# A change to a kernel

A Trainium2 kernel in raw Bass. Each change is traced through the code before it is run; then its result is given, and at the end why.

## The inputs

From the reference program:

~~~python
kernel_name = 'mk_seq_preln_d2_jaxref_r8_4417a1'
~~~

The reference program's inputs, by name, type and shape:

~~~text
L0_attn_x: float32 [2, 1024, 128]
L0_attn_ln1_g: float32 [2, 128]
L0_attn_ln1_b: float32 [2, 128]
L0_attn_ln2_g: float32 [2, 128]
L0_attn_ln2_b: float32 [2, 128]
L0_attn_wq: float32 [2, 128, 128]
L0_attn_bq: float32 [2, 128]
L0_attn_wk: float32 [2, 128, 128]
L0_attn_bk: float32 [2, 128]
L0_attn_wv: float32 [2, 128, 128]
L0_attn_bv: float32 [2, 128]
L0_attn_wo: float32 [2, 128, 128]
L0_attn_w1: float32 [2, 128, 512]
L0_attn_b1: float32 [2, 512]
L0_attn_w2: float32 [2, 512, 128]
L0_ffn_wqkv: float32 [2, 128, 1536]
L0_ffn_q_scale: float32 [2, 64]
L0_ffn_k_scale: float32 [2, 64]
L0_ffn_wo: float32 [2, 512, 128]
L0_ffn_ln_g: float32 [2, 128]
L0_ffn_ln_b: float32 [2, 128]
L0_ffn_w1: float32 [2, 128, 682]
L0_ffn_b1: float32 [2, 682]
L0_ffn_w2: float32 [2, 341, 128]
L0_ffn_b2: float32 [2, 128]
L1_attn_qkv_w: float32 [128, 384]
L1_attn_qkv_b: float32 [384]
L1_attn_rq_w: float32 [128, 32]
L1_attn_rq_b: float32 [32]
L1_attn_rkv_w: float32 [128, 64]
L1_attn_rkv_b: float32 [64]
L1_attn_rout_w: float32 [32, 128]
L1_attn_rout_b: float32 [128]
L1_attn_out_w: float32 [128, 128]
L1_attn_out_b: float32 [128]
L1_attn_gl_w: float32 [8, 1]
L1_attn_gr_w: float32 [8, 1]
L1_ffn_Wr: float32 [128, 64]
L1_ffn_br: float32 [64]
L1_ffn_Wup: float32 [64, 128, 32]
L1_ffn_bup: float32 [64, 32]
L1_ffn_Wgate: float32 [64, 128, 32]
L1_ffn_bgate: float32 [64, 32]
L1_ffn_Wdown: float32 [64, 32, 128]
L1_ffn_bdown: float32 [64, 128]
~~~

## The kernel

This version passes the check below. Parts that the changes do not touch are left out, as marked.

~~~python
from collections import namedtuple
from contextlib import ExitStack
import numpy as np
import concourse.bass as bass
from concourse import mybir
P = 128
T = 2048
SEQ = 1024
NB = T // SEQ
NT = T // P
TPS = SEQ // P
CH = 512
NCH = T // CH
# ... lines 14 to 20 left out
E = 64
EH = 32
GROUP = 64
# ... lines 24 to 36 left out
def build(nc, a, out):
    ctx = ExitStack()
    with ctx, nc.allow_non_contiguous_dma(reason="biases as columns, one element per partition"):
        uses = {}
        def sb(name, shape, dt=F32, stack=ctx):
            uses[name] = uses.get(name, 0) + 1
            return stack.enter_context(nc.sbuf_tensor(name if uses[name] == 1 else f"{name}_{uses[name]}", shape, dt))
        groups = {}
        def sems(phase, names, stack=ctx):
# ... lines 46 to 55 left out
        def chain(eng, sem, base=0):
            count = [0]
            def step(ins):
                count[0] += 1
                ins.then_inc(sem, 1)
                eng.wait_ge(sem, base + count[0])
            return step
        psb = ctx.enter_context(nc.psum_tensor("psb", [P, 8, CH], F32))
        X = sb("X", [P, T])
        H = sb("H", [P, T])
        XL = sb("XL", [P, T])
        ident = sb("ident", [P, P])
# ... lines 68 to 74 left out
        bank = [psb[:, i, :] for i in range(8)]
        def cs(c):
            return slice(c * CH, (c + 1) * CH)
# ... lines 78 to 80 left out
        def layer_norm(tag, src, dst, gain=None, bias=None, loads=None, shift=False, add=None, shifted=None, then=None, squares=None, twice=None, armed=None):
# ... lines 82 to 84 left out
            with ExitStack() as st:
# ... lines 86 to 109 left out
                with nc.Block() as block:
# ... lines 111 to 217 left out
                    def _(dve):
# ... lines 219 to 229 left out
                        def scale(c):
# ... lines 231 to 273 left out
        def full_attention(tag, QH, QL, KH, KL, V, scale, result, bias, loads):
            KB = SEQ // P
            units = [(n, h) for n in range(NT) for h in range(2)]
            NU = len(units)
# ... lines 278 to 573 left out
        def local_maxima(tag, Q, KM, masks, ends, first, MT):
            NG = 2 * NT
            g = scored, maxed, split, turned, moved, cleared = sems("maxima", "scored maxed split turned moved cleared")
            with ExitStack() as st:
                mx = sb(f"{tag}_mx", [P, NT, 4, 4], stack=st)
                parts = sb(f"{tag}_parts", [P, 2, 4, 8, 4], BF16, stack=st)
                rest = sb(f"{tag}_rest", [P, 2, 4, 4], stack=st)
# ... lines 581 to 794 left out
        lg, lb, bo = (sb(f"F_c{n}", [P, 1], stack=fst) for n in range(3))
# ... lines 796 to 840 left out
        with ExitStack() as st:
# ... lines 842 to 866 left out
            loaded, turned, kept, made = sems("start", "loaded turned kept made")
# ... lines 868 to 900 left out
            for l in range(LAYERS):
                with ExitStack() as sa:
# ... lines 903 to 911 left out
                    with ExitStack() as sc:
# ... lines 913 to 942 left out
                        def combine(dve, scale):
                            def rest(n):
# ... lines 945 to 1001 left out
                with ExitStack() as sa:
# ... lines 1003 to 1027 left out
                    def activate(act, finish):
# ... lines 1029 to 1031 left out
                        for u in range(4 * NCH):
# ... lines 1033 to 1035 left out
                            act.activation(sg[:, u % 2, :], bank[u % 4], ACT.Sigmoid, bias=bhs[:, u % 4:u % 4 + 1],
                                           scale=1.702).then_inc(sig_rdy, 1)
# ... lines 1038 to 1063 left out
        with ExitStack() as st:
            layer_norm("n3", X, H, add=H, shifted=XL)
            for l in range(LAYERS):
                with ExitStack() as sa:
# ... lines 1068 to 1074 left out
                    with ExitStack() as sc:
# ... lines 1076 to 1173 left out
                        def activate(act, exp):
                            def stage(n, o):
                                act.activation(hst[:, o, :], hs[:, ds(n * P, P)], ACT.Copy).then_inc(staged, 1)
                            def tile(n, o, first, last):
# ... lines 1178 to 1181 left out
                                act.activation(V[:, ds(n, 1), :, :].rearrange("p o h d -> p (o h d)"), bank[4], ACT.Copy).then_inc(v_kept, 1)
                                if not last:
                                    stage(n + 2, o)
                                act.wait_ge(summed, n + 1)
                                act.activation(rn[:, o, :], rn[:, o, :], ACT.Sqrt).then_inc(rooted, 1)
                            def keep(n):
                                act.wait_ge(turned, n + 1)
                                act.activation(QT[:, :, ds(n * P, P)], bank[5].rearrange("p (j n) -> p j n", n=P), ACT.Copy).then_inc(q_kept, 1)
                                act.activation(KT[:, :, ds(P + n * P, P)], bank[6].rearrange("p (j n) -> p j n", n=P), ACT.Copy).then_inc(k_kept, 1)
# ... lines 1191 to 1212 left out
                g = loaded, drawn, a_rdy, g_rdy, gelu_rdy, hid_out, sum_rdy, added, tabled = sems(
# ... lines 1214 to 1250 left out
                with ExitStack() as sa:
                    gl = sb("F_gl", [P, 2, CH], stack=sa)
                    hb = sb("F_hb", [P, 2, CH], stack=sa)
                    NJ = len(FFN_BLOCKS)
                    NU = NCH * NJ
                    def fetch(sp):
                        if more:
                            issue(sp, drawn, table_parts(l + 1))
                            sp.wait_ge(loaded, issue(sp, loaded, window_weights(l + 1)))
                        else:
                            sp.wait_ge(loaded, issue(sp, loaded, g_weights()))
# ... lines 1262 to 1276 left out
                    def multiply(pe, ready, distribute):
# ... lines 1278 to 1282 left out
                        for u in range(NU):
# ... lines 1284 to 1289 left out
                            pe.matmul(psb[0:m, 2 * (u % 2), :], F_w1[:, FFN_HID + o:FFN_HID + o + m], XL[:, cs(c)], start=True, stop=True).then_inc(g_rdy, 1)
                            pe.matmul(psb[0:m, 2 * (u % 2) + 1, :], F_w1[:, o:o + m], XL[:, cs(c)], start=True, stop=True).then_inc(a_rdy, 1)
# ... lines 1292 to 1299 left out
                    def activate(act, finish):
                        finish(0)
                        act.activation(warm[:], eps[:, 0:1], ACT.Gelu)
                        for u in range(NU):
# ... lines 1304 to 1308 left out
                            act.activation(gl[0:m, u % 2, :], psb[0:m, 2 * (u % 2), :], ACT.Gelu, bias=bag[0:m, 3 + j:4 + j]).then_inc(gelu_rdy, 1)
# ... lines 1310 to 1342 left out
        LH = 4
        LD = LH * DH
        LT = H
        with ExitStack() as st:
            with ExitStack() as sa:
# ... lines 1348 to 1353 left out
                g = loaded, qk_rdy, q_out, k_out, v_rdy, v_out, masked = sems("G1", "loaded qk_rdy q_out k_out v_rdy v_out masked", st)
                def fetch(sp):
                    sp.dma_start(bits[:].bitcast(U16), a["c_bits"]).then_inc(loaded, 16)
                    sp.wait_ge(loaded, 16)
# ... lines 1358 to 1360 left out
                def multiply(pe, ready, distribute):
                    for c in range(NCH):
                        o = 3 * (c % 2)
                        pe.wait_ge(ready, c + 1)
                        for i, out_ in enumerate((q_out, k_out)):
                            if c >= 2:
                                pe.wait_ge(out_, c - 1)
                            pe.matmul(bank[o + i], wqkv[:, i * P:(i + 1) * P], XL[:, cs(c)], start=True, stop=True).then_inc(qk_rdy, 1)
# ... lines 1369 to 1392 left out
                def activate(act, finish):
                    for c in range(NCH):
                        o = 3 * (c % 2)
                        act.wait_ge(qk_rdy, 2 * c + 1)
                        act.activation(QN[:, cs(c)], bank[o], ACT.Identity, bias=bqkv[:, 0:1]).then_inc(q_out, 1)
                        act.wait_ge(qk_rdy, 2 * c + 2)
                        act.activation(KN[:, cs(c)], bank[o + 1], ACT.Identity, bias=bqkv[:, 1:2]).then_inc(k_out, 1)
                        act.wait_ge(v_rdy, c + 1)
                        for j in range(4):
                            own = VM[:, 4 * c + j, :].rearrange("p (h n) -> p h n", h=4)[:, :, 0:P].rearrange("p h (q n) -> p h q n", q=4)[:, :, :, 0:DH]
                            act.activation(own, psb[:, o + 2, j * P:(j + 1) * P].rearrange("p (q h d) -> p h q d", q=4, h=4), ACT.Copy).then_inc(v_out, 1)
# ... lines 1404 to 1420 left out
                g = (rq_rdy, proj, rq_out, keyed, valued, wturned, wkept, composed, settled, emptied, scored, maxed, split, turned, moved, remoted,
                     rescored, exped, mixed, blanked, inverted, latent, rem_rdy, gate_rdy, gate, diff, prod, out_rdy, added) = sems(
# ... lines 1423 to 1430 left out
                rest = sb("G_lrest", [P, 2, NCH, 2, LH], stack=sa)
# ... lines 1432 to 1449 left out
                def multiply(pe, pooled, summed, closed):
                    pe.wait_ge(pooled, 3)
                    pe.wait_ge(summed, 2 * NT - 2)
# ... lines 1453 to 1462 left out
                    pe.wait_ge(summed, 2 * NT)
                    pe.transpose(psb[:, 7, 0:P], wrout[:], ident[:]).then_inc(wturned, 1)
# ... lines 1465 to 1471 left out
                    for f in range(2):
# ... lines 1473 to 1486 left out
                        last.then_inc(scored, 1)
                    for f in range(2):
                        pe.wait_ge(split, 5 * (f + 1))
# ... lines 1490 to 1493 left out
                        last.then_inc(turned, 1)
# ... lines 1495 to 1510 left out
                    for f in range(2):
                        pe.wait_ge(exped, f + 1)
# ... lines 1513 to 1521 left out
                    def remote_gate(c):
                        pe.matmul(bank[c], W23[lane(c), 0:P], LO[lane(c), :], start=False, stop=True, tile_position=(LD * c, 0),
                                  skip_group_check=True).then_inc(gate_rdy, 1)
# ... lines 1525 to 1548 left out
                def activate(act):
                    act.wait_ge(rq_rdy, 1)
                    act.activation(rq[:], bank[4], ACT.Identity, bias=brq[:, 0:1]).then_inc(rq_out, 1)
                    act.wait_ge(wturned, 1)
                    act.activation(wT[:], psb[:, 7, 0:P], ACT.Copy).then_inc(wkept, 1)
                    act.wait_ge(composed, 1)
                    act.activation(W23[:], psb[:, 7, P:3 * P], ACT.Copy)
                    act.activation(bout2[:], psb[:, 7, 3 * P + 1:3 * P + 2], ACT.Identity, bias=bout[:, 0:1])
                    act.activation(cst[:, 0:1], psb[:, 7, 3 * P:3 * P + 1], ACT.Copy).then_inc(settled, 1)
                    act.wait_ge(turned, 1)
                    act.activation(mt[:, part(0)], bank[0][:, part(0)], ACT.Copy).then_inc(moved, 1)
                    for f in range(2):
                        act.wait_ge(rescored, f + 1)
                        act.activation(pr.rearrange("p o (c f x) -> p c f o x", c=NCH, f=2)[:, :, f, :, :],
                                       psb[:, 4 * f:4 * f + 4, :].rearrange("p c (o x) -> p c o x", o=2), ACT.Exp, scale=DH ** -0.5).then_inc(exped, 1)
                    act.activation(warm[:], eps[:, 0:1], ACT.Sigmoid)
                    act.wait_ge(settled, 1)
                    for i, c in enumerate(ORDER):
                        act.wait_ge(gate_rdy, i + 1)
                        act.activation(gt[:, cs(c)], bank[c], ACT.Sigmoid, bias=cst[:, 0:1]).then_inc(gate, 1)
                def side(pool):
                    pool.memset(parts[:], 0.0).then_inc(emptied, 1)
                    pool.wait_ge(emptied, 1)
                    for f in range(2):
                        step = chain(pool, split, 5 * f)
# ... lines 1574 to 1579 left out
                        step(pool.tensor_tensor(rest[:, 0, :, :, :], m, slot[0], ALU.subtract))
                        step(pool.tensor_copy(slot[1], rest[:, 0, :, :, :]))
                        step(pool.tensor_tensor(rest[:, 1, :, :, :], rest[:, 0, :, :, :], slot[1], ALU.subtract))
                        step(pool.tensor_copy(slot[2], rest[:, 1, :, :, :]))
                def combine(dve, close):
# ... lines 1585 to 1591 left out
                    for f in range(2):
                        dve.wait_ge(scored, f + 1)
# ... lines 1594 to 1599 left out
                    dve.wait_ge(turned, 2)
# ... lines 1601 to 1651 left out
        with ExitStack() as st:
            wr = sb("M_wr", [P, E], stack=st)
            br = sb("M_br", [P, E], stack=st)
# ... lines 1655 to 1657 left out
            bu, bg = (sb(f"M_{n}", [P, 3], stack=st) for n in ("bu", "bg"))
# ... lines 1659 to 1663 left out
            def up_weights(b, o):
                return [(wu[:, o, :].rearrange("p (e h) -> p e h", h=EH), a["L1_ffn_Wup"][ds(4 * b, 4)].rearrange("e d h -> d e h")),
                        (wg[:, o, :].rearrange("p (e h) -> p e h", h=EH), a["L1_ffn_Wgate"][ds(4 * b, 4)].rearrange("e d h -> d e h")),
                        (bu[:, o:o + 1], a["L1_ffn_bup"].rearrange("e (h o) -> (e h) o", o=1)[ds(b * P, P), :]),
                        (bg[:, o:o + 1], a["L1_ffn_bgate"].rearrange("e (h o) -> (e h) o", o=1)[ds(b * P, P), :])]
# ... lines 1669 to 1674 left out
                return 16 * len(parts)
            layer_norm("n6", X, XL, loads=lambda sp, sem: issue(
                sp, sem, [(wr[:], a["L1_ffn_Wr"]), (br[:], a["L1_ffn_br"].rearrange("(o e) -> o e", o=1).broadcast_to([P, E])),
                          (qi[:], a["c_ranks"].rearrange("p (o n) -> p o n", o=2)), (tri[:], a["c_before"])] + up_weights(0, 0) + up_weights(1, 1)))
            hall = sb("M_hall", [P, EBLK * T], stack=st)
# ... lines 1680 to 1690 stand in the diff
            half_steps, p = [], 1
            while p < SEQ:
                k = p
                while k:
                    half_steps.append((p, k))
# ... lines 1696 to 1728 stand in the diff
                onesb = sb("M_onesb", [P, 1], BF16, stack=sa)
                onesf = sb("M_onesf", [P, 1], stack=sa)
                fold, carry = centres
                selr = sb("M_selr", [P, 2, P], F32R, stack=sa)
                hb = raw_gates[:, 0:2, :]
                m1 = sb("M_m1", [P, NT], stack=sa)
                G = sb("M_G", [P, NT], stack=sa)
                Gm = sb("M_Gm", [P, NT], stack=sa)
                Gc = sb("M_Gc", [P, NT], stack=sa)
                fewer = sb("M_fewer", [P, NT], stack=sa)
                picks = sb("M_picks", [P, NT], stack=sa)
                need = sb("M_need", [P, 8], stack=sa)
# ... lines 1741 to 1762 stand in the diff
                        for o in range(2):
                            sp.wait_ge(down_n, (2 * i + o - 1) * NCH)
                            issue(sp, down_load[o], down_weights(2 * i + o, o))
                    o = out.rearrange("b (n p) d -> p (b n) d", p=P)
                    for c in range(NCH):
# ... lines 1768 to 1771 left out
                        sp.dma_start(o[:, 4 * c:4 * c + 4, :], H[:, cs(c)].rearrange("p (j n) -> p j n", n=P)).then_inc(stored, 16)
                    sp.wait_ge(stored, 16 * NCH)
                @block.tensor
                def _(pe):
                    def unit(u):
                        b, c = divmod(u, NCH)
                        k = pair_bank[u]
                        if c == 0 and b >= 2:
# ... lines 1780 to 1792 stand in the diff
                            last = pe.matmul(psb[:, h, t * E:(t + 1) * E], XL[:, (h * TPS + t) * P:(h * TPS + t + 1) * P], wr[:], start=True, stop=True)
# ... lines 1794 to 1807 stand in the diff
                            last = pe.transpose(Gb[:, n * P:(n + 1) * P], Gc[:, n:n + 1].broadcast_to([P, P]), ident[:])
                        last.then_inc(spread, 1)
                    for i, m in enumerate(reversed(range(NT))):
                        pe.wait_ge(less, i + 1)
                        for n in range(m + 1, NT):
                            pe.matmul(psb[:, 3, n:n + 1], less_b[:, m % 2, n * P:(n + 1) * P], onesb[:], start=False, stop=False,
                                      skip_group_check=True)
                        pe.wait_ge(tied, i + 1)
                        pe.matmul(psb[:, 3, m:m + 1], tied_b[:, m % 2, :], onesb[:], start=(i == 0), stop=(i == NT - 1),
                                  skip_group_check=True).then_inc(counted, 1)
                        if 1 <= i <= NCH:
                            c = i - 1
                            if c:
                                pe.wait_ge(xkept, c)
                            for j in range(4):
# ... lines 1823 to 1844 stand in the diff
                        pe.wait_ge(hid, u + 1)
                        for j in range(4):
                            last = pe.matmul(psb[:, 4 + c, j * P:(j + 1) * P], hb[:, c % 2, j * P:(j + 1) * P], wd[:, o, :],
                                             start=False, stop=True, skip_group_check=True)
                        last.then_inc(down_n, 1)
                    def pair(i, first):
                        for o in range(2):
                            for c in range(NCH):
# ... lines 1853 to 1855 left out
                                if first and o == 0:
                                    pe.wait_ge(rest, c + 1)
# ... lines 1858 to 1864 left out
                                elif not (first and o == 0):
# ... lines 1866 to 1868 left out
                    def base():
                        pe.wait_ge(loaded, 16 * 6)
                        pe.wait_ge(xkept, NCH)
                        for t in range(NT):
                            if t % 4 == 0:
                                pe.wait_ge(rest, t // 4 + 1)
# ... lines 1875 to 1883 left out
                    down(EBLK * NCH - 1, NCH - 1, 1)
                @block.scalar
                def _(act):
                    def unit(u):
# ... lines 1888 to 1931 stand in the diff
                    with act.Fori(1, PAIRS) as i:
                        for o in range(2):
# ... lines 1934 to 1940 stand in the diff
                        act.activation(H[:, t * P:(t + 1) * P], psb[:, 4, t * P:(t + 1) * P], ACT.Identity,
                                       scale=rden[:, 2 * t:2 * t + 1]).then_inc(inverted, 1)
                @block.gpsimd
                def _(pool):
                    pool.memset(onesf[:], 1.0)
                    pool.memset(onesb[:], 1.0)
                    step = chain(pool, built)
                    step(pool.memset(carry[:], 0.0))
                    for r in range(2):
                        rows = slice(r * E, (r + 1) * E)
# ... lines 1951 to 1976 stand in the diff
                    for h in range(2):
                        dve.wait_ge(logit, h + 1)
                        step(dve.tensor_tensor(halves[h], psb[:, h, :].rearrange("p (t e) -> p t e", e=E),
                                               br[:, :].unsqueeze(1).broadcast_to([P, TPS, E]), ALU.add))
                        step(dve.tensor_reduce(tops[h], halves[h], AX, ALU.max))
                        dve.tensor_tensor(halves[h], halves[h], spreads[h], ALU.subtract).then_inc(shifted, 1)
                    for h in range(2):
# ... lines 1984 to 2015 stand in the diff
                    dve.tensor_reduce(G[:], ranked, AX, ALU.add).then_inc(summed, 1)
                    dve.wait_ge(summed, 1)
                    for h in range(2):
                        for o in range(2):
                            last = dve.tensor_copy(Gc[o * E:(o + 1) * E, h * TPS:(h + 1) * TPS],
# ... lines 2021 to 2028 stand in the diff
                            dve.wait_ge(spread, i // 4 + 1)
                        if i >= 2:
                            dve.wait_ge(counted, i - 1)
                        s = Gc[:, m:m + 1]
                        dve.tensor_scalar(less_b[:, m % 2, m * P:T], Gb[:, m * P:T], s, None, ALU.is_le, ALU.add, accum_out=fewer[:, m:m + 1]).then_inc(less, 1)
                        dve.scalar_tensor_tensor(out=tied_b[:, m % 2, :], in0=Gb[:, m * P:(m + 1) * P], scalar=s, in1=tri[:],
                                                 op0=ALU.is_equal, op1=ALU.mult).then_inc(tied, 1)
                    dve.wait_ge(less, NT)
                    dve.wait_ge(counted, NT)
                    step = chain(dve, rstep)
                    w1, w2, w3 = (FAB[:, i, :] for i in range(3))
                    step(dve.tensor_tensor(picks[:], psb[:, 3, 0:NT], fewer[:], ALU.subtract))
# ... lines 2041 to 2059 stand in the diff
                    for h in range(2):
                        r = slice(h * E, (h + 1) * E)
                        dve.tensor_tensor(FSF[:, h * SEQ:(h + 1) * SEQ], w1[r, :], ST[r, :], ALU.mult).then_inc(chosen, 1)
                    for c in range(NCH):
                        dve.wait_ge(split, c + 1)
                        if c % 2 == 0:
                            dve.wait_ge(chosen, c // 2 + 1)
                        dve.tensor_tensor(FS2[E:P, cs(c)], FSF[:, cs(c)], FS2[0:E, cs(c)], ALU.subtract).then_inc(rest, 1)
                    def pair(i, first):
                        for o in range(2):
                            for c in range(NCH):
# ... lines 2071 to 2073 left out
                                    dve.wait_ge(down_n, u - 1)
                                dve.tensor_tensor(hb[:, c % 2, :], hall[:, ds((2 * i + o) * T + c * CH, CH)], bank[c % 2],
                                                  ALU.mult).then_inc(hid, 1)
                                if first and u == 3:
                                    dve.wait_ge(totalled, 1)
# ... lines 2079 to 2085 stand in the diff
                    dve.wait_ge(xkept, NCH)
                    for t in range(4, NT):
                        if t % 4 == 0:
                            dve.wait_ge(down_n, EBLK * NCH - NCH + t // 4 + 1)
                        dve.scalar_tensor_tensor(out=H[:, t * P:(t + 1) * P], in0=psb[:, 4 + t // 4, t % 4 * P:(t % 4 + 1) * P],
                                                 scalar=rden[:, 2 * t:2 * t + 1], in1=X[:, t * P:(t + 1) * P],
                                                 op0=ALU.mult, op1=ALU.add).then_inc(normed, 1)
def constants():
# ... lines 2094 to 2112 left out
    c["c_xpos"] = np.ascontiguousarray(np.stack([x.reshape(TPS, P, 64).transpose(1, 0, 2).reshape(P, TPS * 64) for x in tabs], 1)
                                       .reshape(P, 4 * TPS * 64).astype(f))
# ... lines 2115 to 2136 left out
    parts += [np.where((g < 8) & (l >= 8 * t + g), f(NEG), f(0)) for t in range(TPS) for _ in range(2)]
# ... lines 2138 to 2141 left out
    c["c_select"] = np.tile((np.arange(E)[:, None] == np.arange(E * EH)[None, :] // EH).astype(f), (2, 1))
    c["c_before"] = (np.arange(P)[:, None] < np.arange(P)[None, :]).astype(f)
    i, m = np.arange(P)[:, None], np.arange(NT)[None, :]
    c["c_ranks"] = np.concatenate([NT * (i // E) + m + 1, BUDGET - P * (NT - m) + 0 * i], 1).astype(f)
# ... lines 2146 to 2169 left out
~~~

## The check

Each version is built for the chip and then run in the instruction-level simulator with its race detector on. The run must end, and the outputs must be finite and agree with the reference within bounds. A version can fail by a data race, a semaphore race, a deadlock, NaN or inf, wrong values, a read of memory that it has not written, or a refusal by the build. The simulator fills memory that was never written with NaN and refuses most reads of bytes that still belong to an earlier tile. The race detector takes semaphore waits and drains, with what follows from them, as order. Queue order serves between TensorE's matmuls and transposes, except in the row-tile case below; on another engine it does not order a compute instruction's write after an earlier compute instruction's read, whatever the distance. It also counts as data races, when nothing orders them, two engines on one PSUM bank and 32-partition quadrant, reads included; two matmuls from different row tiles of one tiling mode into one bank and quadrant; and two Pool instructions in which different Q7 cores both read or both write the same 16 partitions, the cores being counted from each operand's start partition. A wait on an engine's compute instruction covers its earlier compute instructions. Most reads of SBUF or PSUM bytes last written under another tensor's name are refused, padding included.

## Change 1, to the kernel above

~~~diff
--- before.py
+++ after.py
@@ -1680,11 +1680,11 @@
             SAB = sb("M_SAB", [P, 2, SEQ], stack=st)
             FSF = SAB[0:E, :, :].rearrange("p a n -> p (a n)")
             FS2 = sb("M_FS2", [P, T], F32R, stack=st)
-            g = (loaded, load0, load1, load2, up_rdy, gate_rdy, silu, gated, built, logit, soft, shifted, exped, scored, turned, lower, upper, kept,
-                 compared, ended, summed, spread, less, tied, counted, rstep, folded, chosen, split, rest, copied, joined, xturned, xkept,
+            g = (loaded, load0, load1, load2, up_rdy, gate_rdy, silu, built, logit, soft, shifted, exped, scored, turned, kept,
+                 compared, summed, spread, less, tied, counted, rstep, folded, chosen, split, rest, copied, joined, xturned, xkept,
                  down0, down1, picked, fs_rdy, hid, down_n, totalled, inverted, normed, closed, stored) = sems(
-                "M0", "loaded load0 load1 load2 up_rdy gate_rdy silu gated built logit soft shifted exped scored turned lower upper kept "
-                "compared ended summed spread less tied counted rstep folded chosen split rest copied joined xturned xkept "
+                "M0", "loaded load0 load1 load2 up_rdy gate_rdy silu built logit soft shifted exped scored turned kept "
+                "compared summed spread less tied counted rstep folded chosen split rest copied joined xturned xkept "
                 "down0 down1 picked fs_rdy hid down_n totalled inverted normed closed stored", st)
             load = (load0, load1, load2)
             down_load = (down0, down1)
@@ -1696,33 +1696,40 @@
                     k //= 2
                 p *= 2
             NHS = len(half_steps)
-            ends_to = np.cumsum([0] + [int(k != p) for p, k in half_steps]).tolist()
             full_steps, k = [], SEQ // 2
             while k >= GROUP:
                 full_steps.append(k)
                 k //= 2
-            def views(buf, p, k):
-                if k == p:
-                    v = buf.rearrange("p (b o k) -> p b o k", o=2, k=k)
-                    return v[:, :, 0, :], v[:, :, 1, :], None
-                v = buf.rearrange("p (b w) -> p b w", w=2 * p)
-                m = v[:, :, k:2 * p - k].rearrange("p b (m o k) -> p b m o k", o=2, k=k)
-                n = 2 * p // k
-                e = buf.rearrange("p (b c k) -> p b c k", c=n, k=k)[:, :, 0:n:n - 1, :]
-                return m[:, :, :, 0, :], m[:, :, :, 1, :], e
+            def views(buf, k):
+                v = buf.rearrange("p (m o k) -> p m o k", o=2, k=k)
+                return v[:, :, 0, :], v[:, :, 1, :]
+            def step_views(i, low, high, next_low, next_high, c):
+                p, k = half_steps[i]
+                n = half_steps[i + 1][0] // 2 if k == 1 else k // 2
+                lo = low.rearrange("p (m c n) -> p m c n", c=2, n=n)[:, :, c, :]
+                hi = high.rearrange("p (m c n) -> p m c n", c=2, n=n)
+                hi = hi[:, :, 1 - c, ::-1] if k == p and k > 2 else hi[:, :, 1 - c, :] if k == p and k > 1 else hi[:, :, c, :]
+                to = (next_low, next_high)[c]
+                if k == 1:
+                    to = to.rearrange("p (m n a) -> p m n a", a=2, n=n)
+                    return lo, hi, to[:, :, :, 0], to[:, :, :, 1]
+                to = to.rearrange("p (m a n) -> p m a n", a=2, n=n)
+                return lo, hi, to[:, :, 0, :], to[:, :, 1, :]
             NL = 4
             NU = EBLK * NCH
-            TAIL = 5
-            SLOTS = 12
-            LATE = NHS + 1
-            FIRST = NU - 17
-            pair_bank = [(6, 0, 2, 4)[u % 4] if u < NU - TAIL else 0 for u in range(NU)]
+            DURING, AFTER = 6, 4
+            TAIL = DURING + AFTER
+            SLOTS = 10
+            pair_bank = [2 + 2 * (u % 3) if u < NU - TAIL else 0 for u in range(NU)]
             ahead = [max([v for v in range(u) if pair_bank[v] == pair_bank[u]], default=None) for u in range(NU)]
             with ExitStack() as sa, nc.Block() as block:
                 ST = sb("M_ST", [P, SEQ], stack=sa)
                 FAB = sb("M_FAB", [P, 3, SEQ], stack=sa)
-                raw_gates = sb("M_gates", [P, SLOTS - 6, CH], stack=sa)
-                lg = FAB[:, 2, :].rearrange("p (t e) -> p t e", e=E)
+                raw_gates = sb("M_gates", [P, SLOTS - NCH, CH], stack=sa)
+                lg = FAB[:, 2, :].rearrange("p (t h e) -> p t h e", h=2, e=E)
+                lows = [SAB[:, 0, i * CH:(i + 1) * CH] for i in range(2)]
+                highs = [bank[i] for i in range(2)]
+                sign = sb("M_sign", [P, 1], stack=sa)
                 Gb = psb[:, 4:8, :].rearrange("p a n -> p (a n)")
                 less_b = SAB[:, :, :].rearrange("p a n -> p (a n)").bitcast(BF16).rearrange("p (a n) -> p a n", a=2)
                 tied_b = sb("M_tied", [P, 2, P], BF16, stack=sa)
@@ -1741,22 +1748,15 @@
                 def hall_of(u):
                     b, c = divmod(u, NCH)
                     return hall[:, b * T + c * CH:b * T + (c + 1) * CH]
-                def late_gate(u):
-                    i = u - FIRST
-                    k = i % SLOTS
-                    if k < 4:
-                        return H[:, cs(k)]
-                    return FAB[:, 2, cs(k - 4)] if k < 6 else raw_gates[:, k - 6, :]
-                def wait_read(engine, n):
-                    engine.wait_ge(gated, min(n, FIRST))
-                    if n > FIRST:
-                        engine.wait_ge(copied, n - FIRST)
+                def gate_of(u):
+                    k = u % SLOTS
+                    return H[:, cs(k)] if k < NCH else raw_gates[:, k - NCH, :]
                 @block.sync
                 def _(sp):
                     issue(sp, load[2], up_weights(2, 2))
                     issue(sp, loaded, [(bd[0:E, :], a["L1_ffn_bdown"]), (bd[E:P, :], a["L1_ffn_bdown"])] + down_weights(0, 0) + down_weights(1, 1))
                     for b in range(3, EBLK):
-                        wait_read(sp, (b - 2) * NCH)
+                        sp.wait_ge(copied, (b - 2) * NCH)
                         issue(sp, load[b % 3], up_weights(b, b % 3))
                     sp.wait_ge(loaded, 16 * 6)
                     with sp.Fori(1, PAIRS) as i:
@@ -1780,13 +1780,11 @@
                             pe.wait_ge(load[b % 3], (b // 3 + (b % 3 == 2)) * NL * 16)
                         if ahead[u] is not None:
                             pe.wait_ge(silu, ahead[u] + 1)
-                        elif u == 1:
-                            pe.wait_ge(soft, 3)
-                        elif u:
-                            pe.wait_ge(kept, u - 1)
+                        elif u == 2:
+                            pe.wait_ge(kept, 1)
                         pe.matmul(bank[k], wu[:, b % 3, :], XL[:, cs(c)], start=True, stop=True).then_inc(up_rdy, 1)
                         if ahead[u] is not None:
-                            wait_read(pe, ahead[u] + 1)
+                            pe.wait_ge(copied, ahead[u] + 1)
                         pe.matmul(bank[k + 1], wg[:, b % 3, :], XL[:, cs(c)], start=True, stop=True).then_inc(gate_rdy, 1)
                     for h in range(2):
                         for t in range(TPS):
@@ -1794,14 +1792,14 @@
                         last.then_inc(logit, 1)
                     unit(0)
                     unit(1)
-                    for h in range(2):
-                        pe.wait_ge(scored, h + 1)
-                        for t in range(TPS):
-                            last = pe.transpose(psb[0:E, 2 + 2 * h + t // 4, (t % 4) * P:(t % 4 + 1) * P], lg[:, h * TPS + t, :], ident[:])
+                    pe.wait_ge(scored, 2)
+                    for k in (0, 6):
+                        for t in (4, 5, 6, 7, 0, 1, 2, 3) if k == 0 else range(TPS):
+                            last = pe.transpose(psb[:, 1 - t // 4 if k == 0 else k + t // 4, (t % 4) * P:(t % 4 + 1) * P], lg[:, t, :, :].rearrange("p h e -> p (h e)"), ident[:])
                         last.then_inc(turned, 1)
                     for u in range(2, NU - TAIL):
                         unit(u)
-                    wait_read(pe, NU - TAIL)
+                    pe.wait_ge(copied, NU - TAIL)
                     pe.wait_ge(summed, 2)
                     for k in reversed(range(NCH)):
                         for n in range(4 * k, 4 * k + 4):
@@ -1823,22 +1821,21 @@
                                 t = 4 * c + j
                                 last = pe.transpose(psb[:, 2, j * P:(j + 1) * P], X[:, t * P:(t + 1) * P], ident[:])
                             last.then_inc(xturned, 1)
-                        if 7 <= i < 7 + TAIL:
+                        if 7 <= i < 7 + DURING:
                             unit(NU - TAIL + i - 7)
-                    wait_read(pe, NU)
+                    pe.wait_ge(xkept, NCH)
                     pe.wait_ge(built, 6)
                     pe.wait_ge(rstep, 3)
-                    pe.matmul(psb[:, 0, 0:1], fold[:], need[:, 0:1], start=True, stop=True).then_inc(folded, 1)
-                    def idle_products(n):
-                        for _ in range(n):
-                            pe.matmul(bank[1], fold[:], XL[:, 0:CH], start=True, stop=True)
+                    pe.matmul(psb[:, 2, 0:1], fold[:], need[:, 0:1], start=True, stop=True).then_inc(folded, 1)
                     pe.wait_ge(rstep, 7)
-                    pe.matmul(psb[:, 0, 2:3], fold[:], need[:, 3:4], start=True, stop=True).then_inc(folded, 1)
-                    idle_products(2)
+                    pe.matmul(psb[:, 2, 2:3], fold[:], need[:, 3:4], start=True, stop=True).then_inc(folded, 1)
+                    unit(NU - AFTER)
                     pe.wait_ge(rstep, 10)
-                    pe.matmul(psb[:, 0, 4:5], fold[:], need[:, 5:6], start=True, stop=False)
-                    pe.matmul(psb[:, 0, 4:5], carry[:], need[:, 6:7], start=False, stop=True).then_inc(folded, 1)
-                    idle_products(6)
+                    pe.matmul(psb[:, 2, 4:5], fold[:], need[:, 5:6], start=True, stop=False)
+                    pe.matmul(psb[:, 2, 4:5], carry[:], need[:, 6:7], start=False, stop=True).then_inc(folded, 1)
+                    for u in range(NU - AFTER + 1, NU):
+                        unit(u)
+                    pe.wait_ge(copied, NU)
                     def select(u, c, o):
                         pe.matmul(bank[c % 2], selr[:, o, :], FS2[:, cs(c)], start=True, stop=True).then_inc(fs_rdy, 1)
                     def down(u, c, o):
@@ -1888,44 +1885,31 @@
                         b, c = divmod(u, NCH)
                         act.wait_ge(up_rdy, u + 1)
                         act.activation(hall[:, b * T + c * CH:b * T + (c + 1) * CH], bank[pair_bank[u]], ACT.Silu, bias=bu[:, b % 3:b % 3 + 1]).then_inc(silu, 1)
-                        if u >= FIRST:
-                            act.wait_ge(gate_rdy, u + 1)
-                            if u - FIRST >= SLOTS:
-                                act.wait_ge(joined, u - FIRST - SLOTS + 1)
-                            act.activation(late_gate(u), bank[pair_bank[u] + 1], ACT.Identity, bias=bg[:, b % 3:b % 3 + 1]).then_inc(copied, 1)
+                        act.wait_ge(gate_rdy, u + 1)
+                        if u >= SLOTS:
+                            act.wait_ge(joined, u - SLOTS + 1)
+                        act.activation(gate_of(u), bank[pair_bank[u] + 1], ACT.Identity, bias=bg[:, b % 3:b % 3 + 1]).then_inc(copied, 1)
                     for h in range(2):
                         act.wait_ge(shifted, h + 1)
-                        act.activation(lg[:, h * TPS:(h + 1) * TPS, :], lg[:, h * TPS:(h + 1) * TPS, :], ACT.Exp).then_inc(exped, 1)
-                    halves = [psb[0:E, 2 + 2 * h:4 + 2 * h, :].rearrange("p a n -> p (a n)") for h in range(2)]
+                        act.activation(lg[:, :, h, :], lg[:, :, h, :], ACT.Exp).then_inc(exped, 1)
                     unit(0)
-                    act.wait_ge(turned, 1)
-                    act.activation(SAB[0:E, 0, :], halves[0], ACT.Copy).then_inc(lower, 1)
-                    act.activation(ST[0:E, :], halves[0], ACT.Copy).then_inc(kept, 1)
                     unit(1)
-                    act.wait_ge(upper, 1)
-                    act.activation(ST[E:P, :], halves[1], ACT.Copy).then_inc(kept, 1)
-                    unit(2)
-                    for i, (p, k) in enumerate(half_steps):
-                        _, _, e = views(SAB[:, i % 2, :], p, k)
-                        _, _, d = views(SAB[:, 1 - i % 2, :], p, k)
-                        if e is not None:
-                            act.wait_ge(compared, 2 * i)
-                            if ends_to[i]:
-                                act.wait_ge(ended, ends_to[i])
-                            act.activation(d, e, ACT.Copy).then_inc(ended, 1)
-                        unit(i + 3)
-                    for u in range(NHS + 3, NU - TAIL):
+                    act.wait_ge(turned, 2)
+                    act.activation(ST[:, :], psb[:, 6:8, :].rearrange("p a n -> p (a n)"), ACT.Identity, scale=sign[:, 0:1]).then_inc(kept, 1)
+                    for u in range(2, NU - TAIL):
                         unit(u)
                     for c in range(NCH):
                         act.wait_ge(xturned, c + 1)
                         act.activation(X[:, cs(c)], bank[2], ACT.Copy).then_inc(xkept, 1)
-                    for u in range(NU - TAIL, NU):
+                    for u in range(NU - TAIL, NU - AFTER):
                         unit(u)
                     act.wait_ge(built, 6)
                     act.activation(ones2[:], onesf[:, 0:1].broadcast_to([P, 2]), ACT.Copy)
                     act.wait_ge(loaded, 16 * 6)
                     for o in range(2):
                         act.activation(selr[:, o, :], sel[:, o, :], ACT.Copy).then_inc(picked, 1)
+                    for u in range(NU - AFTER, NU):
+                        unit(u)
                     for c in range(NCH):
                         act.wait_ge(chosen, c // 2 + 1)
                         act.activation(FS2[0:E, cs(c)], FSF[:, cs(c)], ACT.Copy).then_inc(split, 1)
@@ -1934,7 +1918,7 @@
                             act.wait_ge(down_load[o], i * 2 * 16)
                             act.wait_ge(fs_rdy, (2 * i + o - 1) * NCH)
                             act.activation(selr[:, o, :], sel[:, o, :], ACT.Copy).then_inc(picked, 1)
-                    act.wait_ge(joined, NU - FIRST)
+                    act.wait_ge(joined, NU)
                     act.wait_ge(inverted, 2)
                     act.wait_ge(down_n, EBLK * NCH - NCH + 1)
                     for t in range(4):
@@ -1951,26 +1935,18 @@
                         for h in range(2):
                             step(pool.tensor_copy(fold[rows, h * E:(h + 1) * E], ident[rows, rows]))
                     pool.tensor_copy(carry[0:E, E:P], ident[0:E, 0:E]).then_inc(built, 1)
-                    pool.wait_ge(spread, 1)
-                    for u in range(FIRST, NU):
-                        pool.wait_ge(copied, u - FIRST + 1)
-                        pool.tensor_tensor(hall_of(u), hall_of(u), late_gate(u), ALU.mult).then_inc(joined, 1)
-                    pool.wait_ge(joined, NU - FIRST)
+                    for u in range(NU):
+                        pool.wait_ge(copied, u + 1)
+                        pool.tensor_tensor(hall_of(u), hall_of(u), gate_of(u), ALU.mult).then_inc(joined, 1)
+                    pool.wait_ge(joined, NU)
                     pool.wait_ge(xkept, 1)
                     pool.wait_ge(inverted, 6)
                     pool.tensor_tensor(H[:, cs(0)], H[:, cs(0)], X[:, cs(0)], ALU.add).then_inc(closed, 1)
                 @block.vector
                 def _(dve):
-                    def unit(u):
-                        if u >= FIRST:
-                            return
-                        b = u // NCH
-                        h = hall_of(u)
-                        dve.wait_ge(silu, u + 1)
-                        dve.wait_ge(gate_rdy, u + 1)
-                        dve.scalar_tensor_tensor(out=h, in0=bank[pair_bank[u] + 1], scalar=bg[:, b % 3:b % 3 + 1], in1=h,
-                                                 op0=ALU.add, op1=ALU.mult).then_inc(gated, 1)
-                    halves = [lg[:, h * TPS:(h + 1) * TPS, :] for h in range(2)]
+                    for h in range(2):
+                        dve.memset(sign[h * E:(h + 1) * E, :], 1.0 - 2.0 * h)
+                    halves = [lg[:, :, h, :] for h in range(2)]
                     tops = [m1[:, h * TPS:(h + 1) * TPS] for h in range(2)]
                     spreads = [t.unsqueeze(2).broadcast_to([P, TPS, E]) for t in tops]
                     step = chain(dve, soft)
@@ -1984,32 +1960,34 @@
                         dve.wait_ge(exped, h + 1)
                         step(dve.tensor_reduce(tops[h], halves[h], AX, ALU.add))
                         step(dve.reciprocal(tops[h], tops[h]))
-                        dve.tensor_tensor(halves[h], halves[h], spreads[h], ALU.mult).then_inc(scored, 1)
-                    dve.wait_ge(turned, 2)
-                    dve.tensor_scalar(SAB[E:P, 0, :], psb[0:E, 4:6, :].rearrange("p a n -> p (a n)"), -1.0, None, ALU.mult).then_inc(upper, 1)
-                    dve.wait_ge(lower, 1)
-                    dve.wait_ge(upper, 1)
-                    for i, (p, k) in enumerate(half_steps):
-                        lo, hi, _ = views(SAB[:, i % 2, :], p, k)
-                        dlo, dhi, _ = views(SAB[:, 1 - i % 2, :], p, k)
+                        if h == 0:
+                            dve.tensor_tensor(halves[h], halves[h], spreads[h], ALU.mult).then_inc(scored, 1)
+                        else:
+                            dve.scalar_tensor_tensor(out=halves[h], in0=halves[h], scalar=-1.0, in1=spreads[h], op0=ALU.mult, op1=ALU.mult).then_inc(scored, 1)
+                    dve.wait_ge(turned, 1)
+                    dve.tensor_copy(lows[0], bank[1]).then_inc(compared, 1)
+                    dve.wait_ge(compared, 1)
+                    for i in range(NHS - 1):
                         if i:
-                            dve.wait_ge(compared, 2 * i)
-                        if ends_to[i]:
-                            dve.wait_ge(ended, ends_to[i])
-                        dve.tensor_tensor(dlo, lo, hi, ALU.max).then_inc(compared, 1)
-                        dve.tensor_tensor(dhi, lo, hi, ALU.min).then_inc(compared, 1)
-                        unit(i)
-                    step = chain(dve, compared, 2 * NHS)
-                    dve.wait_ge(compared, 2 * NHS)
-                    dve.wait_ge(ended, ends_to[NHS])
-                    step(dve.tensor_scalar(FAB[0:E, 0, :], SAB[E:P, NHS % 2, :], -1.0, None, ALU.mult))
-                    unit(NHS)
-                    dve.tensor_tensor(FAB[0:E, 1, :], SAB[0:E, NHS % 2, :], FAB[0:E, 0, :], ALU.max)
-                    step(dve.tensor_tensor(FAB[E:P, 1, :], SAB[0:E, NHS % 2, :], FAB[0:E, 0, :], ALU.min))
+                            dve.wait_ge(compared, 4 * i + 1)
+                        for c in range(2):
+                            lo, hi, dlo, dhi = step_views(i, lows[i % 2], highs[i % 2], lows[1 - i % 2], highs[1 - i % 2], c)
+                            dve.tensor_tensor(dlo, lo, hi, ALU.max).then_inc(compared, 1)
+                            dve.tensor_tensor(dhi, lo, hi, ALU.min).then_inc(compared, 1)
+                    LAST = NHS - 1
+                    dve.wait_ge(compared, 4 * LAST + 1)
+                    runs = SAB[:, 1, :]
+                    order = runs.rearrange("p (m a) -> p m a", a=2)
+                    dve.tensor_tensor(order[:, :, 0], lows[LAST % 2], highs[LAST % 2], ALU.max).then_inc(compared, 1)
+                    dve.tensor_tensor(order[:, :, 1], lows[LAST % 2], highs[LAST % 2], ALU.min).then_inc(compared, 1)
+                    step = chain(dve, compared, 4 * LAST + 3)
+                    dve.wait_ge(compared, 4 * LAST + 3)
+                    step(dve.tensor_scalar(FAB[0:E, 0, :], runs[E:P, :], -1.0, None, ALU.mult))
+                    dve.tensor_tensor(FAB[0:E, 1, :], runs[0:E, :], FAB[0:E, 0, :], ALU.max)
+                    step(dve.tensor_tensor(FAB[E:P, 1, :], runs[0:E, :], FAB[0:E, 0, :], ALU.min))
                     for i, k in enumerate(full_steps):
-                        lo, hi, _ = views(FAB[:, 1 - i % 2, :], k, k)
-                        dlo, dhi, _ = views(FAB[:, i % 2, :], k, k)
-                        unit(LATE + i)
+                        lo, hi = views(FAB[:, 1 - i % 2, :], k)
+                        dlo, dhi = views(FAB[:, i % 2, :], k)
                         dve.tensor_tensor(dlo, lo, hi, ALU.max)
                         step(dve.tensor_tensor(dhi, lo, hi, ALU.min))
                     ranked = FAB[:, 1 - len(full_steps) % 2, :].rearrange("p (q n) -> p q n", n=GROUP)
@@ -2021,8 +1999,6 @@
                                                    G[h * E:(h + 1) * E, :].rearrange("p (m o) -> p m o", o=2)[:, :, o])
                     last.then_inc(summed, 1)
                     dve.tensor_reduce(Gm[:], ranked, AX, ALU.min)
-                    for u in range(LATE + len(full_steps), FIRST):
-                        unit(u)
                     dve.wait_ge(built, 6)
                     for i, m in enumerate(reversed(range(NT))):
                         if i % 4 == 0:
@@ -2041,19 +2017,18 @@
                     step(dve.tensor_tensor(picks[:], picks[:], qi[:, 1, :], ALU.is_lt))
                     step(dve.tensor_reduce(need[:, 0:1], picks[:], AX, ALU.add))
                     dve.wait_ge(folded, 1)
-                    step(dve.tensor_copy(need[:, 1:2], psb[:, 0, 0:1]))
+                    step(dve.tensor_copy(need[:, 1:2], psb[:, 2, 0:1]))
                     step(dve.scalar_tensor_tensor(out=picks[:], in0=qi[:, 0, :], scalar=need[:, 1:2], in1=Gm[:], op0=ALU.is_equal, op1=ALU.mult))
                     step(dve.tensor_scalar(need[:, 2:3], need[:, 1:2], 0.0, BIG, ALU.is_equal, ALU.mult))
                     step(dve.tensor_reduce(need[:, 3:4], picks[:], AX, ALU.add))
                     dve.wait_ge(folded, 2)
-                    step(dve.tensor_tensor(need[:, 4:5], need[:, 2:3], psb[:, 0, 2:3], ALU.add))
-                    dve.wait_ge(kept, 2)
+                    step(dve.tensor_tensor(need[:, 4:5], need[:, 2:3], psb[:, 2, 2:3], ALU.add))
+                    dve.wait_ge(kept, 1)
                     step(dve.tensor_scalar(w2, ST[:, :], need[:, 4:5], None, ALU.is_equal, ALU.add, accum_out=need[:, 6:7]))
                     step(dve.tensor_scalar(w1, ST[:, :], need[:, 4:5], None, ALU.is_gt, ALU.add, accum_out=need[:, 5:6]))
-                    dve.wait_ge(joined, NU - FIRST)
                     step(dve.tensor_tensor_scan(w3, onesf[:, 0:1].broadcast_to([P, SEQ]), w2, 0.0, ALU.mult, ALU.add))
                     dve.wait_ge(folded, 3)
-                    step(dve.scalar_tensor_tensor(out=need[:, 0:1], in0=need[:, 1:2], scalar=float(GROUP), in1=psb[:, 0, 4:5],
+                    step(dve.scalar_tensor_tensor(out=need[:, 0:1], in0=need[:, 1:2], scalar=float(GROUP), in1=psb[:, 2, 4:5],
                                                   op0=ALU.mult, op1=ALU.subtract))
                     step(dve.scalar_tensor_tensor(out=w3, in0=w3, scalar=need[:, 0:1], in1=w2, op0=ALU.is_le, op1=ALU.mult))
                     step(dve.tensor_tensor(w1, w1, w3, ALU.add))
@@ -2079,7 +2054,9 @@
                                     dve.tensor_scalar(rden[:], psb[:, 2, 0:2 * NT], 1e-6, None, ALU.add).then_inc(inverted, 1)
                                     dve.wait_ge(inverted, 1)
                                     dve.reciprocal(rden[:], rden[:]).then_inc(inverted, 1)
+                    dve.wait_ge(joined, NU - SLOTS + 2)
                     pair(0, True)
+                    dve.wait_ge(joined, NU)
                     with dve.Fori(1, PAIRS) as i:
                         pair(i, False)
                     dve.wait_ge(inverted, 2)
~~~

### Trace

1. Diff hunks in order.
   - Semaphores gated, lower, upper and ended are dropped.
   - `views` is simplified and `step_views` is new. TAIL is 6+4, SLOTS is 10, and pair_bank rotates over banks 2, 4, 6, then 0 for the tail.
   - lg becomes (t h e). lows live in SAB[:,0] and highs in banks 0 and 1. `M_sign` is new, and raw_gates keeps 6 slots.
   - `gate_of` replaces late_gate, and the SP load waits use copied.
   - PE: combined transposes into banks 1, 0 and then 6, 7; fold products move to bank 2; the last four units sit among them.
   - ACT: every gate is copied out and ST is made in one instruction. Pool multiplies all units.
   - DVE: new sorting network, units removed, joined waits moved.

2. Constants. E·EH/P = 16 blocks, so NU = 64 and NU-TAIL = 54. half_steps has 1+2+...+10 = 55 entries. raw_gates was 12-6 = 6 slots and is now 10-4 = 6, so space grows only by `M_sign`, one column.

3. Is the sort still a sort? Step 0 is (1,1), with n = 2//2 = 1. lo and hi are [P,256,1], and max/min go to a=0/1 of array c. The index before a k=1 step is the address without bit 0. Splitting by n=p makes c the bit 2p, and (m n a) puts bit 0 back.
   - Step 1 is (2,2): n=1, and hi takes 1-c, the reversed partner of two.
   - Step 3 is (4,4): n=2, and hi takes 1-c with `::-1`, so low r meets high 3-r. The min is stored at r and not at its mirror. That reverses the lower half, which remains bitonic, so the following k=2, k=1 steps still sort it.
   - A middle step (8,4) has n=2, c is bit 2, and `(m a n)` inserts bit 4's result. This is the correct index with bit 2 removed.
   - The last step, i=54 (512,1), reads lows[0] and highs[0] and writes SAB[:,1] pairwise. Lows are only in SAB[:,0], so nothing overlaps. The result is descending.

4. Is the order between the two halves kept? The second half of the scores is multiplied by -1 (`scalar=-1.0`), so rows E:P hold negated values. After sorting, `FAB[0:E,0]` = -runs[E:P] ascends while runs[0:E] descends. Max and min therefore give two bitonic sets, as full_steps needs. `views(buf, k)` equals the old k==p branch.

5. Does ST hold exact scores? Transposing `lg[:, t, :, :]`, 128 columns, puts h=0 on rows 0..63 and h=1 on 64..127. ACT Identity with scale +1/-1 restores them exactly, so the later is_equal against the threshold still matches. `sign` is memset by DVE on both halves before scored, and ACT reads it after turned 2, which PE raises after scored 2. The chain orders it.

6. DVE ordering in the network. compared is 1 after the copy from bank 1. Each step adds four, so before step i it is 4i+1: 1, 5, ..., 217 at i=54. The wait `4 * i + 1` covers both the read of fresh values and the overwrite of arrays read at step i-1. Step 0 writes bank 1, which the copy read, and the wait on compared 1 precedes it. The chain base is 217+2 = 219 = 4·54+3. Each DVE instruction has one PSUM input, and the fp32 writes to PSUM are legal.

7. Are the negative slice and the interleaved lg a problem? The Trainium skill's VectorE page allows step -1 even for its fast mode, so the pattern is legal for the engine. Whether the AP slice accepts it rests on the library; nothing printed contradicts it. ACT Exp on lg[:,:,0,:] may run beside DVE on lg[:,:,1,:], but the element sets are disjoint.

8. PSUM banks at the start. Logits use 0 and 1. DVE's reads of them precede scored 2, then PE writes 0 and 1 and raises turned 1. DVE then owns 0 and 1. Units 0 and 1 use 2..5. The second transposes use 6 and 7; ACT reads them, and unit 2 (bank 6) waits `kept` 1. Unit 3 uses bank 2 behind silu 1 and copied 1. Units 4..53 follow the same three-unit distance.

9. Banks at the tail. PE waits copied 54 and summed 2 before writing 4..7, 3, 2 and then 0. DVE's last use of banks 0 and 1 precedes summed. Unit 54 has no predecessor, and that wait covers it. Units 54..59 run at i = 7..12, each behind the previous silu/copied. X transposes in bank 2 end at i=4, and ACT reads are closed by `pe.wait_ge(xkept, NCH)` before fold. DVE steps are 3 at need0, 4 at the copy, 7 at need3, 8 at need4 and 10 at w1. Each fold product therefore comes after the DVE read of bank 2. The last bank 2 read precedes rest, which base awaits.

10. Could the engines wait in a circle? ACT order is units 0, 1, kept, 2..53, xkept, 54..59, selr, 60..63, split. PE order is units 0, 1, transposes, 2..53, counting with xturned and 54..59, fold 1, fold 2, 60, fold 3, 61..63. ACT unit u≥10 awaits joined u-9. Pool needs only copied for that unit, so joined 54 for unit 63 arrives. DVE's counting waits need only PE, whose tail units need ACT and SP's loads, which wait for `copied`. split waits for chosen, which DVE reaches after fold 3, issued before unit 61. No cycle appears.

11. SP loads. Block b overwrites slot b-3, whose last unit is 4(b-2)-1. `copied` ≥ (b-2)·4 follows its gate read of bg and its matmuls. The previous load of that slot was already awaited.

12. Gate slots. Unit u writes slot u%10 after joined u-9, which is unit u-10 multiplied. hb is raw_gates 0 and 1, slots 4 and 5, last used by units 54 and 55. joined ≥ 56 before pair(0) covers both, and hall units 0..7. Later pairs wait for joined 64. The removed joined wait before the scan guarded FAB[:,2] as a gate slot, no longer used so. The readers of lg there are transposes ended by turned 2, behind kept 1. H slots 0..3 serve 60..63; ACT's final writes await joined 64, and DVE passed the same count.

13. After copied 64, select may use banks 0 and 1. less_b over SAB is written after the chain waited on the last reads of runs. Pool's products span all 128 partitions with every operand at partition 0, so each core keeps its own rows. Omitted lines in pair and base could name a dropped value, but none is printed.

14. Weighing: no step leads to a failure. The riskiest new access is the DVE use of banks 0 and 1 as sort storage beside PE, closed by `pe.wait_ge(summed, 2)`. The reversed slice is the residual doubt for the build. The forecast is a pass.

Verdict before the run: it passes the check (chance of passing: 83 in 100).

### Result

The version passed the check. It also gave the right result on a Trainium2 chip.

## Why change 1 passed

A near version deadlocked:

~~~text
DeadlockException: Deadlock detected!
simulate(): machine quiescent with 44 timeline(s) still parked — deadlock:
  core 0 I-14486: parked on SemWait { wait: SyncWait { sync_type: semaphore, id: 167, ant_name: Some("M0_rstep"), wait_mode: sem_ge_imm, wait_value: Some(10), wait_reg: None }, receive_overhead_ns: 29 }
  core 0 I-15011: parked on SemWait { wait: SyncWait { sync_type: semaphore, id: 197, ant_name: Some("M0_up_rdy"), wait_mode: sem_ge_imm, wait_value: Some(62), wait_reg: None }, receive_overhead_ns: 8 }
[cut]
~~~

From that version to this one:

~~~diff
--- before.py
+++ after.py
@@ -2024,5 +2024,5 @@
                     dve.wait_ge(folded, 2)
                     step(dve.tensor_tensor(need[:, 4:5], need[:, 2:3], psb[:, 2, 2:3], ALU.add))
-                    dve.wait_ge(kept, 2)
+                    dve.wait_ge(kept, 1)
                     step(dve.tensor_scalar(w2, ST[:, :], need[:, 4:5], None, ALU.is_equal, ALU.add, accum_out=need[:, 6:7]))
                     step(dve.tensor_scalar(w1, ST[:, :], need[:, 4:5], None, ALU.is_gt, ALU.add, accum_out=need[:, 5:6]))
~~~

The change cuts the increments of `kept` from two to one. The earlier kernel filled ST with two ACT copies, each with `then_inc(kept, 1)`. Now one `act.activation(ST[:, :], ..., ACT.Identity, scale=sign[:, 0:1]).then_inc(kept, 1)` writes all 128 partitions. Every wait on `kept` must therefore ask for at most 1, and DVE's now reads `dve.wait_ge(kept, 1)` before ST is compared with the threshold.

The near version differs only there, with `dve.wait_ge(kept, 2)`, which nothing can meet. By the printed steps DVE has then raised `rstep` to 8, at `need[:, 4:5]`. Steps 9 and 10 are the two compares behind the wait.

PE issues `unit(NU - AFTER)`, unit 60, and stops at `pe.wait_ge(rstep, 10)`, which is the message's `M0_rstep` wait for 10. Unit 61 is never issued, so `up_rdy` ends at 61. ACT's `act.wait_ge(up_rdy, u + 1)` for unit 61 is the message's `M0_up_rdy` wait for 62. The DVE wait on `kept` is not in the uncut part of the message, but the one differing line fixes it. The rule comes from the code: a wait may not exceed the sum of the increments.

The trace in hindsight. The forecast was right. Recounted: 55 half steps, `compared` base 219, `rstep` 8 at need4 and 10 at w1, `joined` 54 for unit 63 and 56 before `pair(0, True)`.

Step 10 decided the absence of deadlock but never tested DVE's `kept` wait between `rstep` 8 and 9. It took for granted that DVE reaches `chosen` "after fold 3". Steps 5 and 8 touch `kept` 1 or its single producer, without that wait; step 12's "behind `kept` 1" rests on it but does not compare its value with the increments.

Step 7 left the `::-1` slice to the library; the result settles that it builds and computes correctly. Step 13 rested on left-out lines in `pair` and `base`; the pass settles these for the simulator, and the chip run gave right values.

To carry over. When a change merges two producing instructions into one, recount the semaphore's total and compare it with every remaining wait on it, including a distant one on another engine, as with `kept` here.
